# Per-unit schedule of the layer-1 recurrence steps, and new places for the state splits that share the state ring

A Trainium2 kernel in raw Bass, reviewed for correctness before it was run.

## The reference

~~~python
import numpy as np
import jax
import jax.numpy as jnp
def _softmax(x, axis=-1):
    return jax.nn.softmax(x, axis=axis)
def _gelu(x):
    return jax.nn.gelu(x, approximate=True)
def _silu(x):
    return jax.nn.silu(x)
def _sigmoid(x):
    return jax.nn.sigmoid(x)
def _layernorm(x, axis=-1, eps=1e-05):
    m = jnp.mean(x, axis=axis, keepdims=True)
    v = jnp.var(x, axis=axis, keepdims=True)
    return (x - m) / jnp.sqrt(v + eps)
def _scatter_add(tgt, idx, src, axis=0):
    return tgt.at[idx].add(src)
def _segment_sum(src, seg, n):
    return jax.ops.segment_sum(src, seg, n)
kernel_name = 'mk_prb_d2_jaxref_r8_cd10b5'
def setup_inputs(seed: int=0):
    np.random.seed(seed)
    _w = jnp.asarray
    def _L0_attn_setup():
        import jax, jax.numpy as jnp
        import numpy as np
        EPS = 1e-15
        HEAD_DIM = 32
        PAD_VAL = 1.0
        key = jax.random.key(seed)
        k1, k2, k3, k4 = jax.random.split(key, 4)
        B, N, C = (2, 512, 256)
        s = 1.0 / np.sqrt(C).astype(np.float32)
        x = jax.random.normal(k1, (B, N, C), jnp.float32)
        w_qkv = jax.random.normal(k2, (3 * C, C), jnp.float32) * s
        w_proj = jax.random.normal(k3, (C, C), jnp.float32) * s
        b_proj = jax.random.normal(k4, (C,), jnp.float32) * 0.01
        return {'x': x, 'w_qkv': w_qkv, 'w_proj': w_proj, 'b_proj': b_proj}
    _L0_attn_in = _L0_attn_setup()
    def _L0_ffn_setup():
        import jax, jax.numpy as jnp
        import numpy as np
        B, S, D = (2, 256, 256)
        MOE_D = 176
        E = 16
        K = 6
        ALPHA = 0.001
        def _moe_forward(x, gate_w, w_gate, w_up, w_down):
            b, s, d = x.shape
            T = b * s
            h = x.reshape(T, d)
            logits = h @ gate_w.T
            scores = jax.nn.softmax(logits.astype(jnp.float32), axis=-1)
            topk_w, topk_idx = jax.lax.top_k(scores, K)
            cw = jnp.zeros((T, E), jnp.float32)
            cw = cw.at[jnp.arange(T)[:, None], topk_idx].add(topk_w)
            y = jnp.zeros((T, d), x.dtype)
            for e in range(E):
                g = h @ w_gate[e].T
                u = h @ w_up[e].T
                out = jax.nn.silu(g) * u @ w_down[e].T
                y = y + cw[:, e:e + 1].astype(x.dtype) * out
            counts = jnp.sum(jax.nn.one_hot(topk_idx.reshape(b, s * K), E, dtype=jnp.float32), axis=1)
            ce = counts * (E / (s * K))
            scores_bse = scores.reshape(b, s, E)
            aux = jnp.mean(jnp.sum(ce * scores_bse.mean(axis=1), axis=1)) * ALPHA
            return (y.reshape(b, s, d), aux)
        key = jax.random.key(seed)
        ks = jax.random.split(key, 5)
        sd = 1.0 / np.sqrt(D)
        sm = 1.0 / np.sqrt(MOE_D)
        return {'x': jax.random.normal(ks[0], (B, S, D), jnp.float32), 'gate_w': jax.random.normal(ks[1], (E, D), jnp.float32) * sd, 'w_gate': jax.random.normal(ks[2], (E, MOE_D, D), jnp.float32) * sd, 'w_up': jax.random.normal(ks[3], (E, MOE_D, D), jnp.float32) * sd, 'w_down': jax.random.normal(ks[4], (E, D, MOE_D), jnp.float32) * sm}
    _L0_ffn_in = _L0_ffn_setup()
    def _L1_attn_setup():
        import jax, jax.numpy as jnp
        import numpy as np
        DIM = 256
        HIDDEN = 512
        BATCH = 4
        SEQ = 256
        key = jax.random.key(seed)
        ks = jax.random.split(key, 4)
        scale_in = 1.0 / np.sqrt(DIM)
        scale_out = 1.0 / np.sqrt(HIDDEN)
        return {'x': jax.random.normal(ks[0], (BATCH, SEQ, DIM), dtype=jnp.float32), 'W_in': jax.random.normal(ks[1], (HIDDEN, DIM), dtype=jnp.float32) * scale_in, 'b_in': jnp.zeros((HIDDEN,), dtype=jnp.float32), 'W_out': jax.random.normal(ks[2], (DIM, HIDDEN), dtype=jnp.float32) * scale_out, 'b_out': jnp.zeros((DIM,), dtype=jnp.float32), 'gamma': jnp.ones((HIDDEN,), dtype=jnp.float32), 'beta': jnp.zeros((HIDDEN,), dtype=jnp.float32)}
    _L1_attn_in = _L1_attn_setup()
    def _L1_ffn_setup():
        import jax, jax.numpy as jnp
        import numpy as np
        B, S, H = (2, 128, 256)
        E, K, F = (8, 2, 176)
        N_SHARED = 2
        FS = F * N_SHARED
        ROUTED_SCALE = 1.0
        def _swiglu_mlp(x, wg, wu, wd):
            return jax.nn.silu(x @ wg.T) * (x @ wu.T) @ wd.T
        key = jax.random.key(seed)
        ks = jax.random.split(key, 8)
        def w(k, shape, fan_in):
            return jax.random.normal(k, shape, jnp.float32) * (1.0 / np.sqrt(fan_in))
        return {'hidden_states': jax.random.normal(ks[0], (B, S, H), jnp.float32), 'gate_weight': w(ks[1], (E, H), H), 'w_gate': w(ks[2], (E, F, H), H), 'w_up': w(ks[3], (E, F, H), H), 'w_down': w(ks[4], (E, H, F), F), 'sw_gate': w(ks[5], (FS, H), H), 'sw_up': w(ks[6], (FS, H), H), 'sw_down': w(ks[7], (H, FS), FS)}
    _L1_ffn_in = _L1_ffn_setup()
    _d = {'L0_attn_x': _L0_attn_in['x'], 'L0_attn_w_qkv': _L0_attn_in['w_qkv'], 'L0_attn_w_proj': _L0_attn_in['w_proj'], 'L0_attn_b_proj': _L0_attn_in['b_proj'], 'L0_ffn_gate_w': _L0_ffn_in['gate_w'], 'L0_ffn_w_gate': _L0_ffn_in['w_gate'], 'L0_ffn_w_up': _L0_ffn_in['w_up'], 'L0_ffn_w_down': _L0_ffn_in['w_down'], 'L1_attn_W_in': _L1_attn_in['W_in'], 'L1_attn_b_in': _L1_attn_in['b_in'], 'L1_attn_W_out': _L1_attn_in['W_out'], 'L1_attn_b_out': _L1_attn_in['b_out'], 'L1_attn_gamma': _L1_attn_in['gamma'], 'L1_attn_beta': _L1_attn_in['beta'], 'L1_ffn_gate_weight': _L1_ffn_in['gate_weight'], 'L1_ffn_w_gate': _L1_ffn_in['w_gate'], 'L1_ffn_w_up': _L1_ffn_in['w_up'], 'L1_ffn_w_down': _L1_ffn_in['w_down'], 'L1_ffn_sw_gate': _L1_ffn_in['sw_gate'], 'L1_ffn_sw_up': _L1_ffn_in['sw_up'], 'L1_ffn_sw_down': _L1_ffn_in['sw_down']}
    _x0 = _d['L0_attn_x']
    _d['L0_attn_x'] = jax.random.normal(jax.random.fold_in(jax.random.key(seed), 1), (4, 512, 256), dtype=_x0.dtype)
    del _x0
    return _d
def reference(L0_attn_x, L0_attn_w_qkv, L0_attn_w_proj, L0_attn_b_proj, L0_ffn_gate_w, L0_ffn_w_gate, L0_ffn_w_up, L0_ffn_w_down, L1_attn_W_in, L1_attn_b_in, L1_attn_W_out, L1_attn_b_out, L1_attn_gamma, L1_attn_beta, L1_ffn_gate_weight, L1_ffn_w_gate, L1_ffn_w_up, L1_ffn_w_down, L1_ffn_sw_gate, L1_ffn_sw_up, L1_ffn_sw_down):
    def _L0_attn_ref(x, w_qkv, w_proj, b_proj):
        import jax, jax.numpy as jnp
        import numpy as np
        EPS = 1e-15
        HEAD_DIM = 32
        PAD_VAL = 1.0
        B, N, C = x.shape
        d = HEAD_DIM
        h = C // d
        qkv = (x @ w_qkv.T).reshape(B, N, 3, C)
        q, k, v = (qkv[:, :, 0], qkv[:, :, 1], qkv[:, :, 2])
        def to_heads(t):
            return t.reshape(B, N, h, d).transpose(0, 2, 3, 1)
        q = jax.nn.relu(to_heads(q))
        k = jax.nn.relu(to_heads(k))
        v = to_heads(v)
        v_pad = jnp.pad(v, ((0, 0), (0, 0), (0, 1), (0, 0)), constant_values=PAD_VAL)
        vk = jnp.einsum('bhen,bhdn->bhed', v_pad, k)
        out = jnp.einsum('bhed,bhdn->bhen', vk, q)
        out = out[:, :, :-1] / (out[:, :, -1:] + EPS)
        out = out.reshape(B, C, N).transpose(0, 2, 1)
        return out @ w_proj.T + b_proj
    def _L0_ffn_ref(x, gate_w, w_gate, w_up, w_down):
        import jax, jax.numpy as jnp
        import numpy as np
        B, S, D = (2, 256, 256)
        MOE_D = 176
        E = 16
        K = 6
        ALPHA = 0.001
        def _moe_forward(x, gate_w, w_gate, w_up, w_down):
            b, s, d = x.shape
            T = b * s
            h = x.reshape(T, d)
            logits = h @ gate_w.T
            scores = jax.nn.softmax(logits.astype(jnp.float32), axis=-1)
            topk_w, topk_idx = jax.lax.top_k(scores, K)
            cw = jnp.zeros((T, E), jnp.float32)
            cw = cw.at[jnp.arange(T)[:, None], topk_idx].add(topk_w)
            y = jnp.zeros((T, d), x.dtype)
            for e in range(E):
                g = h @ w_gate[e].T
                u = h @ w_up[e].T
                out = jax.nn.silu(g) * u @ w_down[e].T
                y = y + cw[:, e:e + 1].astype(x.dtype) * out
            counts = jnp.sum(jax.nn.one_hot(topk_idx.reshape(b, s * K), E, dtype=jnp.float32), axis=1)
            ce = counts * (E / (s * K))
            scores_bse = scores.reshape(b, s, E)
            aux = jnp.mean(jnp.sum(ce * scores_bse.mean(axis=1), axis=1)) * ALPHA
            return (y.reshape(b, s, d), aux)
        y, _aux = _moe_forward(x, gate_w, w_gate, w_up, w_down)
        return y
    def _L1_attn_ref(x, W_in, b_in, W_out, b_out, gamma, beta):
        import jax, jax.numpy as jnp
        import numpy as np
        DIM = 256
        HIDDEN = 512
        BATCH = 4
        SEQ = 256
        u = jnp.einsum('bsd,hd->bsh', x, W_in) + b_in
        def step(state, u_t):
            s = jnp.tanh(u_t + state * gamma + beta)
            return (s, s)
        init = jnp.zeros((x.shape[0], W_in.shape[0]), dtype=x.dtype)
        _, states = jax.lax.scan(step, init, jnp.swapaxes(u, 0, 1))
        states = jnp.swapaxes(states, 0, 1)
        y = jnp.einsum('bsh,dh->bsd', states, W_out) + b_out
        return y
    def _L1_ffn_ref(hidden_states, gate_weight, w_gate, w_up, w_down, sw_gate, sw_up, sw_down):
        import jax, jax.numpy as jnp
        import numpy as np
        B, S, H = (2, 128, 256)
        E, K, F = (8, 2, 176)
        N_SHARED = 2
        FS = F * N_SHARED
        ROUTED_SCALE = 1.0
        def _swiglu_mlp(x, wg, wu, wd):
            return jax.nn.silu(x @ wg.T) * (x @ wu.T) @ wd.T
        b, s, h = hidden_states.shape
        x = hidden_states.reshape(-1, h)
        T = x.shape[0]
        logits = x.astype(jnp.float32) @ gate_weight.astype(jnp.float32).T
        scores = jax.nn.softmax(logits, axis=-1)
        topk_w, topk_idx = jax.lax.top_k(scores, K)
        topk_w = topk_w / (jnp.sum(topk_w, axis=-1, keepdims=True) + 1e-20)
        topk_w = topk_w * ROUTED_SCALE
        cw = jnp.zeros((T, E), jnp.float32).at[jnp.arange(T)[:, None], topk_idx].add(topk_w)
        g = jax.nn.silu(jnp.einsum('th,efh->tef', x, w_gate)) * jnp.einsum('th,efh->tef', x, w_up)
        expert_out = jnp.einsum('tef,ehf->teh', g, w_down)
        y = jnp.einsum('te,teh->th', cw, expert_out).reshape(b, s, h)
        y = y + _swiglu_mlp(x, sw_gate, sw_up, sw_down).reshape(b, s, h)
        return y
    x = L0_attn_x
    xn = _layernorm(x, axis=-1)
    x = x + _L0_attn_ref(xn, L0_attn_w_qkv, L0_attn_w_proj, L0_attn_b_proj) + _L0_ffn_ref(xn, L0_ffn_gate_w, L0_ffn_w_gate, L0_ffn_w_up, L0_ffn_w_down)
    xn = _layernorm(x, axis=-1)
    x = x + _L1_attn_ref(xn, L1_attn_W_in, L1_attn_b_in, L1_attn_W_out, L1_attn_b_out, L1_attn_gamma, L1_attn_beta) + _L1_ffn_ref(xn, L1_ffn_gate_weight, L1_ffn_w_gate, L1_ffn_w_up, L1_ffn_w_down, L1_ffn_sw_gate, L1_ffn_sw_up, L1_ffn_sw_down)
    return x
_drawn_inputs = setup_inputs
def setup_inputs(seed=0):
    import zlib
    import numpy as np
    out = dict(_drawn_inputs(seed))
    spreads = {'L1_attn_b_in': (0.0, 0.1),
     'L1_attn_b_out': (0.0, 0.1),
     'L1_attn_gamma': (1.0, 0.2),
     'L1_attn_beta': (0.0, 0.1)}
    factors = {'L0_attn_b_proj': 2.816}
    for name, (base, spread) in spreads.items():
        noise = np.random.default_rng([zlib.crc32(name.encode()), seed]).standard_normal(out[name].shape)
        drawn = base * np.exp(spread * noise) if base else spread * noise
        out[name] = jnp.asarray(drawn.astype(out[name].dtype))
    for name, factor in factors.items():
        out[name] = (out[name] * factor).astype(out[name].dtype)
    return out
~~~

## The kernel before

This version passed the check below.

Parts that the change does not touch are left out, as marked.

~~~python
import concourse.bass as bass
from concourse import mybir
from contextlib import ExitStack
P = 128
BATCH, SEQ, DIM = 4, 512, 256
KD = DIM // P
BLOCKS = SEQ // P
COLS = BATCH * P
HEAD = 32
EPS_ATTN = 1e-15
EPS_NORM = 1e-5
EPS_TOPK = 1e-20
FE = 176
E0, K0 = 16, 6
E1, K1, SHARED = 8, 2, 2
CH0 = E0 * FE // P
CH1 = -(-(E1 + SHARED) * FE // P)
CHUNKS = (CH0, CH1)
UNITS0, UNITS1 = FE // CH0, FE // (CH1 - 1)
UNITS_LAST = FE - (CH1 - 1) * UNITS1
UNITS_SHARED = P - E1 * UNITS1
SHARED_LAST = SHARED * FE - (CH1 - 1) * UNITS_SHARED
assert UNITS0 * CH0 == FE and E1 * UNITS_LAST + SHARED_LAST <= min(P, E0 * UNITS_LAST) and E0 * UNITS1 >= P
HIDDEN = 512
KH = HIDDEN // P
LANES = KH * BATCH
W_SCALE = 64.0
H_SCALE = 64.0
Y_DESCALE = 1.0 / (W_SCALE * H_SCALE)
PIECE = 768
QKV, MISC, CHUNK0, REC = 0, 2, 3, 3 + CH0
SLOTS = REC + 3
EARLY = 8
WARM_UP = 16
STEPS = 12
HALF = STEPS // 2
SLOTTED = 6
UNIT_STEPS = {"S": SLOTTED, "R": SLOTTED + 1}
GROUPS = ((0, 1), (2, 3))
CAP = 2 * COLS
TILES = 23
REGION = E1 * CAP + TILES * P
ROWS = P + len(GROUPS) * REGION
FILL_PARTS = (18, 15)
HF = FE // 2
SHARED_ROWS = (120, 120, 112)
assert (len(GROUPS[0]) * COLS * K1 + E1 * (P - 1)) // P <= TILES and sum(SHARED_ROWS) == SHARED * FE
UNITS = ([("S", 0, g) for g in range(3)]
         + [("R", 2 * r // TILES, r) for r in range(len(GROUPS) * TILES // 2)]
         + [("S", j, g) for j in (1, 2, 3) for g in range(3)])
DENSE0 = BLOCKS * CH0
PAIRS_OF_TILES = len(GROUPS) * TILES // 2
assert len(GROUPS) * TILES == 2 * PAIRS_OF_TILES
RING_XG, RING_YG = 4, 16
RING_T = 2 * P
SPLIT_AT = (0, 32, 64)
def build(nc, x, weights, consts, vectors, out):
    f32, f16, bf16, i32 = mybir.dt.float32, mybir.dt.float16, mybir.dt.bfloat16, mybir.dt.int32
    ALU, ACT, AX = mybir.AluOpType, mybir.ActivationFunctionType, mybir.AxisListType
    DS = bass.ds
    xrows = nc.dram_tensor("xrows", [ROWS, 2 * DIM], f16, kind="Internal").ap()
    yrows = nc.dram_tensor("yrows", [ROWS, DIM], f32, kind="Internal").ap()
    parked = [nc.dram_tensor(f"parked{n}", [P, size], f16, kind="Internal").ap()
              for n, size in enumerate(((E1 + SHARED) * 8 * FE, 4 * E1 * DIM))]
    ctx = ExitStack()
    with ctx:
        def sb(name, shape, dt=f32):
            return ctx.enter_context(nc.sbuf_tensor(name, shape, dt))
        def sem(name):
            return ctx.enter_context(nc.semaphore(name))
        W = sb("W", [P, SLOTS, 2, PIECE], f16)
# ... lines 72 to 74 left out
        RING = sb("RING", [P, RING_T, 2 * LANES])
        SH = sb("SH", [P, 2, LANES, P], f16)
# ... lines 77 to 81 left out
        BD = sb("BD", [P, BATCH, 2, P + P // HEAD])
# ... lines 83 to 85 left out
        CS = sb("CS", [P, 2, COLS])
        XR = sb("XR", [P, BATCH, 2 * DIM], f16)
        cwT = sb("cwT", [P, BLOCKS, COLS], bf16)
        cst = sb("cst", [P, 2 * P])
        identb = sb("identb", [P, P], bf16)
        vec = sb("vec", [P, 3 * KH + 2 * KD])
        ubias = sb("ubias", [P, KH])
        unused = sb("unused", [P, 1])
        stats = sb("stats", [P, BATCH, 6])
# ... lines 95 to 111 left out
        seen = sb("seen", [P, E1])
        first_row = sb("first_row", [P, len(GROUPS), E1])
        row_id = sb("row_id", [P, BLOCKS, BATCH, K1], i32)
        share_of = sb("share_of", [P, BLOCKS, K1, BATCH])
# ... lines 116 to 119 left out
        tile_no = sb("tile_no", [P, TILES])
        tile_base = sb("tile_base", [P, len(GROUPS), TILES])
        passed = sb("passed", [P, TILES, E1])
        tile_sum = sb("tile_sum", [P, TILES])
        tile_row = sb("tile_row", [P, len(GROUPS), TILES], i32)
        tile_expert = sb("tile_expert", [P, len(GROUPS), TILES], i32)
        ident, mask = cst[:, 0:P], cst[:, P:2 * P]
        def scratch(n, dt=f32):
# ... lines 128 to 140 left out
        EXPERT = 8 * FE
# ... lines 142 to 148 left out
        DOWN_AT, SPARE_DOWN_AT, YG_AT = 10 * 2 * PIECE, RING_T * 2 * LANES, 16 * 2 * PIECE
# ... lines 150 to 154 left out
        SHARED_DOWN = QKV
        assert (E1 + SHARED) * EXPERT <= DOWN_AT and DOWN_AT + 4 * E1 * DIM <= YG_AT
        XG = [pair[:, n * 2 * COLS:(n + 1) * 2 * COLS].rearrange("p (two c n) -> p two c n", two=2, c=2 * KD)
              for pair in (BD[:, :, :, :].rearrange("p b h e -> p (b h e)").bitcast(f16),
                           CS[:, :, :].rearrange("p a n -> p (a n)").bitcast(f16)) for n in range(2)]
        YG = flat[:, YG_AT:YG_AT + 2 * RING_YG * DIM].bitcast(f32).rearrange("p (g d) -> p g d", g=RING_YG)
        def bank(name):
            return ctx.enter_context(nc.psum_tensor(name, [P, 512], f32))
        G = bank("G")
        U = [bank("U0"), bank("U1")]
        C = bank("C")
        HT = (C, G)
        held_gamma = C[:, 512 - 2 * LANES:512]
        Y = [[bank("Y00"), bank("Y01")], [bank("Y10"), bank("Y11")]]
        SUM = P + 1
        IN_G = 2 * BATCH - 6
# ... lines 171 to 223 left out
        state_done = sem("state_done")
        states_head = sem("states_head")
        states_out = sem("states_out")
        attend_done = sem("attend_done")
# ... lines 228 to 244 left out
        tile_head = sem("tile_head")
        tile_tail = sem("tile_tail")
        tile_down = sem("tile_down")
        tile_y = sem("tile_y")
        y_stored = [sem("y_stored0"), sem("y_stored1")]
        yg_loaded = [sem(f"yg_loaded{n}") for n in range(RING_YG)]
        combined = sem("combined")
        bias_made = sem("bias_made")
        parked_out = [sem("parked_out0"), sem("parked_out1")]
        parked_back = [sem("parked_back0"), sem("parked_back1")]
        shared_added = sem("shared_added")
        CONSTS_MADE = BATCH + 3
        PAIRS = CH0 // 2
        FIRST_TICK = 7
        TICKS0 = (BLOCKS - 1) * PAIRS - FIRST_TICK
        UNITS_HELD = (0, 1, 2, 28, 29)
        def tick_of(j, k):
            return (j - 1) * PAIRS + k - FIRST_TICK
        def loads(j, k):
            if j == 0 and k < (SLOTS - EARLY) // 2:
                return 2, EARLY, 0
            return None
        CHUNK_PIECE = SLOTS
        DOWN_PIECE = CHUNK_PIECE + CH1
        DOWN_EXPERTS = ((0, 3), (3, 6), (6, 8))
        SHARED_PIECE = DOWN_PIECE + 2 * len(DOWN_EXPERTS)
        PAIR_PIECES = {(0, 10): (28, 29), (1, 0): (30, 31, 32, 33), (1, 1): (34, 35, 36, 37), (1, 2): (38, 39, 40, 41),
                       (1, 5): (42,), (1, 6): (43,), (1, 7): (44,), (1, 8): (45,), (1, 9): (46,), (1, 10): (47,),
                       (3, 4): (48,)}
        assert SHARED_PIECE == 48
        SUM_COPY, SUM_TURN, NORM, NORM_TURN, INPUT_A, INPUT_B = 1, 2, 2, 4, 5, 6
        LOGITS, EXP, ROUTE, RANK, TABLE, SCATTER, SPREAD = 5, 6, 7, 9, 10, 10, 10
        QUERY, NUMER = 7, 8
        O_TURN, PROJECT = 0, 2
        FIRST_NUMER, FIRST_O_TURN, FIRST_PROJECT = 1, 2, 3
        EARLY_ROUTE = (1, 3, 5)
        FIRST_SPLIT, FIRST_ATTEND = (2, 2, 3, 3), 8
        def stages(phase):
            j = phase
            own, other = Y[phase % 2], Y[(phase + 1) % 2]
            front = [[] for _ in range(PAIRS)]
            woven = [[] for _ in range(PAIRS)]
            if phase == 0:
                front[FIRST_NUMER].append(("numer", (0, other, (0, 1, 2))))
                front[FIRST_O_TURN].append(("o_turn", (0, other)))
                front[FIRST_PROJECT].append(("project", (0, own)))
                for i, k in enumerate(EARLY_ROUTE):
                    woven[k].append(("route", (i + 1, 0)))
                    front[k + 2].append(("cw_turn", (i + 1, C)))
                front[0].append(("sorter", ()))
                for k in range(PAIRS):
                    front[k].append(("fill", (0, k)))
            else:
# ... lines 298 to 302 left out
                woven[NORM].append(("norm", (phase - 1, 0)))
                woven[NORM + 1].append(("norm", (phase - 1, STEPS)))
                front[NORM_TURN].append(("norm_turn", (r, other)))
                front[NORM_TURN].append(("rows", (phase - 1, 0)))
# ... lines 307 to 315 left out
                woven[RANK].append(("place", (phase - 1, 0)))
                front[SCATTER].append(("scatter", (phase - 1, 0)))
                if phase == 1:
                    for k in range(FILL_PARTS[0] - PAIRS):
                        front[3 + k].append(("fill", (0, PAIRS + k)))
                for part in range(FILL_PARTS[1]):
                    if part // PAIRS == phase - 2:
                        front[part % PAIRS].append(("fill", (1, part)))
                if phase == 2:
                    woven[TABLE].append(("table", (0, 0)))
                if phase > 1:
                    for b in range(1, BATCH):
                        front[b - 1].append(("scatter", (phase - 2, b)))
            if phase < BLOCKS - 1:
                front[QUERY].append(("query", (phase + 1, other)))
                front[NUMER].append(("numer", (phase + 1, other, (0, 1) if phase else (0, 1, 2))))
                front[SPREAD].append(("spread", (phase + 1, other[0] if phase else C)))
            if phase == BLOCKS - 1:
                for c in range(KH):
                    front[FIRST_SPLIT[c]].append(("split_states", (0, c)))
                front[FIRST_ATTEND].append(("attend", (0, other)))
            if phase == 1:
                front[FIRST_TICK].append(("first_tick", ()))
                front[FIRST_TICK].append(("hold_gamma", (phase,)))
            elif 1 < phase:
                front[FIRST_TICK].append(("more_inputs", (phase,)))
            return front, woven
        UNIT_FRONT = {
            0: [("scatter", (2, 1))],
            1: [("scatter", (2, 2))],
            2: [("sum_copy", (3, Y[1])), ("scatter", (2, 3))],
            3: [("sum_turn", (3, Y[1]))],
            5: [("shared_add", (0, Y[0])), ("norm_turn", (7, Y[1]))],
            6: [("logits", (7, Y[1][1]))],
            7: [("inputs", (3, 0, Y[1]))],
            8: [("inputs", (3, 2, Y[1]))],
            9: [("rank", (3, Y[1][1]))],
            10: [("more_inputs", (4,)), ("scatter", (3, 0)), ("scatter", (3, 1))],
            11: [("scatter", (3, 2)), ("scatter", (3, 3))],
            14: [("attend", (1, Y[1]))],
            25: [("attend", (2, Y[1]))],
            28: [("hold_gamma", (BLOCKS,))],
            31: [("shared_add", (1, Y[1]))],
            34: [("shared_add", (2, Y[0]))],
        }
        GATHERS = {**{18 + n: (2 * n, 2 * n + 2) for n in range(8)}, 29: (16, 32)}
        COMBINES = {**{19 + n: (2 * n, 2 * n + 2) for n in range(8)}, 31: (16, 20), 32: (20, 24), 33: (24, 28)}
        UNIT_GAPS = {(5, 3): ("rows", (3, 0)), (5, 5): ("rows", (3, 1)),
                     (7, 0): ("input_copy", (3, 0, Y[1][0])), (7, 2): ("input_copy", (3, 1, Y[1][1])), (6, 4): ("exp", (7,)),
                     (8, 0): ("input_copy", (3, 2, Y[1][0])), (8, 2): ("input_copy", (3, 3, Y[1][1])),
                     **{(1 + c, 3): ("states_head", (1, c)) for c in range(KH)},
                     **{(1 + c, 5): ("states_tail", (1, c)) for c in range(KH)},
                     **{(20 + c, 3): ("states_head", (2, c)) for c in range(KH)},
                     **{(20 + c, 5): ("states_tail", (2, c)) for c in range(KH)},
                     **{(30 + c, 2): ("states_head", (3, c)) for c in range(KH)},
                     **{(30 + c, 4): ("states_tail", (3, c)) for c in range(KH)}}
        COMBINED_BEFORE = (0, 16, 28)
        SORTER_MADE = 6
        UNIT_WOVEN = {3: ("norm", 3, 0, 2), 4: ("norm", 3, 12, 2), 7: ("route", 7, 0, 1), 8: ("route", 7, 6, 1),
                      9: ("place", 3, 0, 1), 10: ("place", 3, 6, 1), 11: ("table", 1, 0, 1), 12: ("table", 1, 6, 1)}
        def run_phase(eng, phase, pair, share, steps=False):
            front, woven = ([[s for s in at if s[0] in share] for at in table] for table in stages(phase))
            kinds = [(0 <= tick_of(phase, k), loads(phase, k), PAIR_PIECES.get((phase, k), ())) for k in range(PAIRS)]
            def cut(k):
                return (k in (0, 1) or front[k] or woven[k] or woven[k - 1] or kinds[k] != kinds[k - 1]
                        or (steps and kinds[k][0]))
            cuts = [k for k in range(PAIRS) if cut(k)] + [PAIRS]
            for a, b in zip(cuts, cuts[1:]):
                for name, args in front[a]:
                    share[name](*args)
                ticks, load, late = kinds[a]
# ... lines 387 to 396 left out
            if name in share:
                share[name](*args)
        def unit_front(u, share):
            for name, args in UNIT_FRONT.get(u, ()):
                if name in share:
                    share[name](*args)
        def after(eng, semaphore, value):
            if not isinstance(value, int) or value > 0:
                eng.wait_ge(semaphore, value)
        def kind(n):
            return UNITS[n - DENSE0][0] if n >= DENSE0 else "D"
        def dense_units(n):
            return sum(1 for m in range(DENSE0, n) if kind(m) == "S") + min(n, DENSE0)
        LATE = DENSE0 + 26
        def steps_to(u):
            return STEPS * TICKS0 + sum(UNIT_STEPS[UNITS[m][0]] for m in range(u))
        def group_of_pair(r):
            return (2 * r + 1) // TILES
        def pairs_of_groups(count, parity):
            return (-(-TILES * count // 2) + 1 - parity) // 2
        def tiles_of(table_):
            return table_[0:1, :, :].rearrange("o g t -> o (g t)")
        def tile_pairs(n):
            return sum(1 for m in range(DENSE0, n) if kind(m) == "R")
        def rows_of(n):
            return P if n < DENSE0 else HF if kind(n) == "R" else SHARED_ROWS[UNITS[n - DENSE0][2]]
        def gated_through(n):
            return (tile_gated, 2 * tile_pairs(n + 1)) if kind(n) == "R" else (gated_done, dense_units(n + 1))
        def tail_through(n):
            if kind(n) == "R":
                return tile_tail, tile_pairs(n + 1)
            if n >= LATE:
                return late_tail, dense_units(n + 1) - dense_units(LATE)
            return htail_done, dense_units(n + 1)
        def staged(piece):
            counts = {SHARED_PIECE: len(shared_rows()) + 1}
            counts.update({DOWN_PIECE + n: len(down_rows(n // 3)) for n in range(SHARED_PIECE - DOWN_PIECE)})
            return 16 * sum(counts.get(p, 1) for p in range(EARLY + piece % 2, piece + 1, 2))
        def shared_rows():
            parts = [(c // 5, c % 5 * UNITS_SHARED, c, E1 * UNITS1, UNITS_SHARED) for c in range(CH1 - 1)]
            return parts + [(2, 3 * UNITS_SHARED, CH1 - 1, E1 * UNITS_LAST, SHARED_LAST)]
        def down_rows(half):
            parts = []
            for c in range(CH1):
                units = UNITS1 if c < CH1 - 1 else UNITS_LAST
                lo, hi = max(c * UNITS1, half * HF), min(c * UNITS1 + units, (half + 1) * HF)
                if lo < hi:
                    parts.append((c, units, lo - c * UNITS1, hi - c * UNITS1, lo - half * HF))
# ... lines 445 to 458 left out
        def out_bias(layer, dh):
            at = 3 * KH + layer * KD + dh
            return vec[:, at:at + 1]
        def spread_slot(phase):
# ... lines 463 to 475 left out
        PRODUCT = P + P // HEAD
        PRODUCTS_OF = ((0, 3), (3, 6), (6, 2 * BATCH))
# ... lines 478 to 483 left out
        def _(sp):
# ... lines 485 to 515 left out
            def load_shared_down():
                buffer, loaded = buffer_of(SHARED_PIECE)
                for g, at, c, first, count in shared_rows():
                    sp.dma_start(buffer[at:at + count, g * DIM:(g + 1) * DIM],
                                 weights[SLOTS + c, first:first + count, 4 * P:PIECE]).then_inc(loaded, 16)
                at = 3 * KH + KD
                with nc.allow_non_contiguous_dma(reason="one row of 256"):
                    sp.dma_start(buffer[SHARED_ROWS[0]:SHARED_ROWS[0] + 1, 0:DIM].rearrange("o (h n) -> o h n", h=KD),
# ... lines 524 to 534 left out
            def load_tiles(r):
                group = group_of_pair(r)
                if r == 0 or group > group_of_pair(r - 1):
                    sp.wait_ge(table_done, 2 * (group + 1))
                    sp.wait_ge(scattered, 16 * K1 * BATCH * len(GROUPS[0]) * (group + 1))
                if r == 0:
                    sp.wait_ge(num_done, 3 * BLOCKS)
# ... lines 542 to 579 left out
        def _(pe):
            def weight(slot, part, off):
                return W[:, DS(slot, 1), part, off:off + P].rearrange("p o n -> p (o n)")
            PRODUCTS = ((0, 0), (0, 1), (1, 0))
# ... lines 584 to 625 left out
            def query(j, pair):
                if j == 0:
                    pe.wait_ge(xtail_done, KD * BLOCKS)
                elif j > 1:
                    pe.wait_ge(u_copied, KH * (j - 1))
                    pe.wait_ge(shifted_done, BLOCKS + j - 1)
                for h in range(2):
# ... lines 633 to 669 left out
            def attend(j, pair):
                pe.wait_ge(states_out, KH * (j + 1))
                onto = j == BLOCKS - 1
                if j == 0:
                    pe.wait_ge(u_copied, KH * (BLOCKS - 1))
                elif j == 1:
                    pe.wait_ge(rank_read, BLOCKS)
                    pe.wait_ge(u_copied, KH * BLOCKS)
                elif j == 2:
                    pe.wait_ge(attended, 4)
# ... lines 680 to 698 left out
            def inputs(j, c0, pair):
                pe.wait_ge(xtail_done, KD * (BLOCKS + j + 1))
                if c0:
                    pe.wait_ge(u_copied, KH * j + c0)
                if j == 0:
                    pe.wait_ge(pieces_split, SLOTS)
# ... lines 705 to 716 left out
            def rank(j, bank_):
# ... lines 718 to 725 left out
                else:
                    pe.wait_ge(u_copied, KH * BLOCKS)
                    pe.wait_ge(shifted_done, 2 * BLOCKS)
                here = chosen[:, :, :].rearrange("p b e -> p (b e)")
# ... lines 730 to 781 left out
            query(0, Y[1])
            pe.wait_ge(sel_made, 2 * len(SPLIT_AT))
            spread(0, C)
            def gate_up(j, c, a):
# ... lines 786 to 817 left out
            def shared_gate_up(n, j, g):
# ... lines 819 to 826 left out
                product(G, 0).then_inc(gate_done, 1)
                pe.wait_ge(*gated_through(n - 1 if kind(n - 1) == "R" else n - 2))
                product(U[a], KD).then_inc(up_done, 1)
            def shared_down(n, j, g):
# ... lines 831 to 876 left out
            def h_turn(n):
                r = tile_pairs(n)
                if r == 0:
                    pe.wait_ge(rank_read, BLOCKS - 1)
                    pe.wait_ge(z_done, steps_to(3))
                pe.wait_ge(silu_done, dense_units(n))
                after(pe, tile_head, r - 1)
# ... lines 884 to 935 left out
        def _(act):
# ... lines 937 to 997 left out
            def input_copy(j, c, bank_):
                act.wait_ge(u_done, KH * j + c + 1)
                if j < 2 and c == 0:
                    act.wait_ge(parked_out[j], 16)
                if j >= 2 and c == 0:
                    act.wait_ge(z_done, P * (j - 1))
                nc.scalar.activation(inputs_of(j, c),
                                     bank_[:, :].rearrange("p (b t) -> p b t", b=BATCH), ACT.Identity,
                                     bias=ubias[:, c:c + 1], scale=1.0 / W_SCALE).then_inc(u_copied, 1)
            def split_states(j, c):
                act.wait_ge(state_done, P * (j + 1))
                after(act, attend_done, 2 * j)
                if c == 0 and wraps(j):
                    nc.scalar.activation(SH[:, 0, :, P - 1], RING[:, 0, ::2], ACT.Copy, scale=H_SCALE)
                nc.scalar.activation(states_held(j, 0, c), states_of(j, c), ACT.Copy, scale=H_SCALE)\
                  .then_inc(states_head, 1)
            def spread(phase, bank_):
                act.wait_ge(spread_done, phase + 1)
# ... lines 1016 to 1025 left out
            share = {"fill": fill, "spread": spread, "norm_turn": norm_turn, "exp": exp, "cw_turn": cw_turn, "query": query,
                     "o_turn": o_turn, "rows": rows,
                     "sum_copy": sum_copy, "inputs": inputs, "split_states": split_states}
            gaps = {"rows": rows, "input_copy": input_copy, "exp": exp, "states_head": split_states}
            for s in reversed(range(CHUNK0)):
                split_early(s)
# ... lines 1032 to 1079 left out
                act.wait_ge(tile_down, r + 1)
                if r < 2:
                    act.wait_ge(y_turned, 2 * BLOCKS)
                after(act, y_stored[r % 2], 32 * (r // 2))
                nc.scalar.activation(yT[r % 2], Y[0][r % 2][:, :], ACT.Copy, scale=Y_DESCALE).then_inc(tile_y, 1)
            def step(tick, i):
                if tick is None:
                    return
                state_at(STEPS * tick + i)
            def state_at(t):
                if t >= SEQ:
                    return
                act.wait_ge(z_done, t + 1)
                nc.scalar.activation(RING[:, (t + 1) % RING_T, ::2], zbuf[:, 1::2], ACT.Tanh).then_inc(state_done, 1)
            def unit_step(u, i):
                state_at(steps_to(u) + i)
                unit_gap(u, i, gaps)
            for phase in range(BLOCKS):
                def pair(k, tick, pieces, late, woven):
                    n = phase * CH0 + 2 * k
                    for a in range(2):
                        step(tick, HALF * a)
                        silu(n + a, a)
                        for i in range(1, HALF - 1):
                            step(tick, HALF * a + i)
                        if a or phase or not isinstance(k, int) or k:
                            h_head(n + a - 1, 1 - a)
                        step(tick, HALF * a + HALF - 1)
                        for piece in late[a * (len(late) // 2):len(late) if a else len(late) // 2]:
                            split_sorted(piece)
                    for a, piece in enumerate(pieces):
                        split_staged(piece, a)
                run_phase(act, phase, pair, share, steps=True)
            def head(n):
                if kind(n) == "R":
                    tile_head_of(n)
                else:
                    h_head(n, n % 2)
            in_front = {name: stage_ for name, stage_ in share.items() if name != "inputs"}
            for u in range(len(UNITS)):
                n = DENSE0 + u
                unit_front(u, in_front)
                unit_step(u, 0)
                if kind(n - 3) == "R":
                    tile_y_of(n - 3)
                unit_step(u, 1)
                if kind(n) == "S":
                    silu(n, n % 2)
                    unit_step(u, 2)
                    unit_step(u, 3)
                    head(n - 1)
                    unit_step(u, 4)
                else:
                    tile_silu_of(n, 0)
                    unit_step(u, 2)
                    head(n - 1)
                    unit_step(u, 3)
                    tile_silu_of(n, 1)
                    unit_step(u, 4)
                for i in range(5, UNIT_STEPS[kind(n)]):
                    unit_step(u, i)
            n = DENSE0 + len(UNITS)
            act.wait_ge(down_done, dense_units(n - 2))
            head(n - 1)
        @block.vector
        def _(dve):
            ordered = [0]
            def mark(ins):
                ordered[0] += 1
                return ins.then_inc(dve_order, 1)
            def settle():
                dve.wait_ge(dve_order, ordered[0])
            def norm(j, part, weaving=True):
                if part in (0, 4, 5, 6, 7, 8, 9, 10, 11):
                    settle()
# ... lines 1155 to 1210 left out
            def logits(r, bank_):
                E = (E0, E1)[r // BLOCKS]
# ... lines 1213 to 1215 left out
                if r:
                    dve.wait_ge(shifted_done, r)
                mark(nc.vector.tensor_reduce(gmax[:, :], lg, AX.X, ALU.max))
                settle()
                nc.vector.tensor_tensor(gexp[:, r % BLOCKS, :, 0:E], lg,
                                        gmax[:, :].unsqueeze(2).broadcast_to([P, BATCH, E]),
                                        ALU.subtract).then_inc(shifted_done, 1)
            def route(r, part):
                layer = r // BLOCKS
                E, K = ((E0, K0), (E1, K1))[layer]
# ... lines 1226 to 1250 left out
                elif part == 2:
                    for b in range(BATCH):
                        mark(nc.vector.max(gtop[:, b, :], gprob[:, b, 0:E]))
                elif part == 3:
                    mark(nc.vector.memset(gtop[:, :, K:8], -1.0))
# ... lines 1256 to 1390 left out
            def first_tick():
                dve.wait_ge(u_copied, KH)
                dve.wait_ge(parked_out[0], 16)
                mark(nc.vector.memset(RING[:, 0, ::2], 0.0))
                settle()
            def more_inputs(blocks):
                dve.wait_ge(u_copied, KH * blocks)
            def split_states(j, c):
                dve.wait_ge(states_head, KH * j + c + 1)
                if c == 0 and wraps(j):
                    nc.vector.scalar_tensor_tensor(out=SH[:, 1, :, P - 1], in0=RING[:, 0, ::2],
# ... lines 1402 to 1414 left out
            def shared_add(j, pair):
                dve.wait_ge(attended, 2 if j == 0 else 2 * (BLOCKS - 1))
                after(dve, combined, COMBINED_BEFORE[j] if j < BLOCKS - 1 else K1 * BATCH * BLOCKS)
                dve.wait_ge(x_added, 2 * (j + 1))
                dve.wait_ge(down_done, dense_units(DENSE0 + UNITS.index(("S", j, 2)) + 1))
                for half in range(2):
                    if j == BLOCKS - 1:
# ... lines 1422 to 1440 left out
            share = {"hold_gamma": hold_gamma, "logits": logits, "route": route, "numer": numer, "o_turn": o_turn,
                     "attend": attend, "place": place, "table": table, "shared_add": shared_add, "sum_turn": sum_turn, "norm": norm, "norm_turn": norm_turn, "first_tick": first_tick,
                     "more_inputs": more_inputs, "split_states": split_states}
            def block_stats(j):
                dve.wait_ge(x_loaded[j], 16)
# ... lines 1446 to 1452 left out
            for j in range(BLOCKS):
# ... lines 1454 to 1462 left out
                else:
# ... lines 1464 to 1466 left out
                    norm_turn(j, Y[1])
            for part in range(STEPS):
                route(0, part)
            logits(BLOCKS - 1, C)
# ... lines 1471 to 1477 left out
            def step(tick, i, held=False):
                if tick is None:
                    return
                scan_at(STEPS * tick + i, held)
            def scan_at(t, held):
                if t >= SEQ:
                    return
# ... lines 1485 to 1519 left out
            for phase in range(BLOCKS):
                def pair(k, tick, pieces, late, woven):
# ... lines 1522 to 1526 left out
                    for a in range(2):
                        step_and(HALF * a)
                        if a or phase or not isinstance(k, int) or k:
                            gated(n + a - 1, 1 - a)
                        for i in range(1, HALF - 1):
                            step_and(HALF * a + i)
                        weighed(phase, n + a, a)
                        step_and(HALF * a + HALF - 1)
                        for piece in late[a * (len(late) // 2):len(late) if a else len(late) // 2]:
                            split_sorted(piece)
                    for a, piece in enumerate(pieces):
                        split_tail(piece, piece, stage[:, a, :])
                run_phase(dve, phase, pair, share, steps=True)
            for u in range(len(UNITS)):
                n = DENSE0 + u
                def unit_step(i):
                    scan_at(steps_to(u) + i, u in UNITS_HELD)
                    if u in UNIT_WOVEN and i < SLOTTED:
                        name, block_, first, each = UNIT_WOVEN[u]
                        for part in range(each):
                            share[name](block_, first + each * i + part)
                    unit_gap(u, i, {"states_tail": split_states})
                unit_front(u, share)
                unit_step(0)
                if u == 0:
                    gated(n - 1, 1)
                if kind(n - 2) == "R":
                    tile_tail_of(n - 2)
                unit_step(1)
                unit_step(2)
                if kind(n) == "R":
                    tile_gated_of(n, 0)
                unit_step(3)
                if kind(n) == "S":
                    gated(n, n % 2)
                    if u < 2:
                        dve.wait_ge(down_done, n - 1)
                        nc.vector.memset(hl[96:P, u, :], 0.0).then_inc(bias_made, 1)
                        nc.vector.memset(hh[96:P, u, :], H_SCALE).then_inc(bias_made, 1)
                unit_step(4)
                if n > LATE:
                    late_tail_of(n - 1)
                if kind(n) == "R":
                    tile_gated_of(n, 1)
                for i in range(5, UNIT_STEPS[kind(n)]):
                    unit_step(i)
                for i in range(*COMBINES.get(u, (0, 0))):
                    combine(i)
            late_tail_of(DENSE0 + len(UNITS) - 1)
            for i in range(COMBINED_BEFORE[2], K1 * BATCH * BLOCKS):
                combine(i)
            shared_add(BLOCKS - 1, Y[1])
        @block.gpsimd
        def _(pool):
            nc.gpsimd.memset(zeros[:, :], 0.0).then_inc(zeros_made, 1)
            def split_tail(s, heads, n):
                scaled = early[:, s * PIECE:(s + 1) * PIECE]
                pool.wait_ge(heads_split, heads + 1)
                nc.gpsimd.tensor_scalar(scaled, scaled, W_SCALE, None, ALU.mult).then_inc(early_scaled, 1)
                pool.wait_ge(early_scaled, n + 1)
# ... lines 1587 to 1593 left out
            for b in range(BATCH):
                nc.gpsimd.tensor_copy(gam[:, :].rearrange("p (c b two) -> p c b two", b=BATCH, two=2)[:, :, b, 1],
                                      vec[:, 0:KH]).then_inc(consts_made, 1)
            nc.gpsimd.tensor_tensor(ubias[:, :], vec[:, KH:2 * KH], vec[:, 2 * KH:3 * KH], ALU.add)\
              .then_inc(consts_made, 1)
            nc.gpsimd.tensor_copy(identb[:, :], ident).then_inc(consts_made, 1)
            nc.gpsimd.memset(sel[:, :], 0.0).then_inc(pool_order, 1)
            pool.wait_ge(pool_order, 1)
            for r, at in enumerate(SPLIT_AT):
# ... lines 1603 to 1608 left out
                nc.gpsimd.affine_select(out=rows, in_=rows, compare_op=ALU.is_ge, fill=0.0, base=UNITS0 - 1,
                                        pattern=[[-1, P]], channel_multiplier=UNITS0).then_inc(sel_made, 1)
            pool.wait_ge(sel_made, 2 * len(SPLIT_AT))
            for n, s in enumerate(range(CHUNK0, EARLY)):
                split_tail(s, s, n + 1)
# ... lines 1614 to 1620 left out
            def sorter():
                before = 1 + len(SPLIT_AT)
                nc.gpsimd.memset(ones_row[:, :], 1.0).then_inc(sorter_made, 1)
                nc.gpsimd.memset(tri[:, :, :], 1.0).then_inc(pool_order, 1)
                nc.gpsimd.iota(row_id[:, 0, 0, 0:1], [[0, 1]], base=0, channel_multiplier=1).then_inc(pool_order, 1)
                nc.gpsimd.iota(tile_expert[:, 0, :], [[1, TILES]], base=0, channel_multiplier=0).then_inc(pool_order, 1)
                for g in range(len(GROUPS)):
                    first = P + g * REGION
                    nc.gpsimd.iota(counted[:, g, :], [[CAP, E1]], base=first, channel_multiplier=0)\
                      .then_inc(pool_order, 1)
                    nc.gpsimd.iota(tile_row[:, g, :], [[P, TILES]], base=first, channel_multiplier=0)\
                      .then_inc(pool_order, 1)
                pool.wait_ge(pool_order, before + 3 + 2 * len(GROUPS))
                nc.gpsimd.affine_select(out=tri[:, 0, :], in_=tri[:, 0, :], compare_op=ALU.is_ge, fill=0.0, base=-1,
                                        pattern=[[1, P]], channel_multiplier=-1).then_inc(sorter_made, 1)
# ... lines 1636 to 1638 left out
            def rows(j, half):
                pool.wait_ge(xr_head, j + 1)
                pair = slice(2 * half, 2 * half + 2)
                nc.gpsimd.tensor_tensor(XR[:, pair, DIM:2 * DIM], xn[:, pair, :], XR[:, pair, 0:DIM], ALU.subtract)\
                  .then_inc(xr_tail, 1)
            def scatter(j, b):
                pool.wait_ge(filled[0], 16 * FILL_PARTS[0])
                pool.wait_ge(row_done, j + 1)
                pool.wait_ge(xr_tail, 2 * (j + 1))
                for k in range(K1):
                    nc.gpsimd.indirect_dma_start(xrows, bass.IndirectOffsetOnAxis(row_id[:, j, b, k:k + 1], 0),
                                                 XR[:, b, :], None).then_inc(scattered, 16)
            share = {"sorter": sorter, "rows": rows, "scatter": scatter}
            def gather(i):
                j, b, k = block_of_gather(i)
# ... lines 1654 to 1668 left out
            def store_tiles(r):
# ... lines 1670 to 1673 left out
                for t in range(2):
                    row = pool.value_load(rows[:, 2 * r + t:2 * r + t + 1], min_val=P, max_val=ROWS - P)
                    nc.gpsimd.dma_start(yrows[DS(row, P), :], yT[r % 2][:, t * DIM:(t + 1) * DIM])\
                      .then_inc(y_stored[r % 2], 16)
            for u in range(len(UNITS)):
                n = DENSE0 + u
                if kind(n - 1) != "R" and n <= LATE:
                    h_tail(n - 1, (n - 1) % 2)
                unit_front(u, share)
                for i in range(SLOTTED):
                    unit_gap(u, i, {"rows": rows})
                if u >= 3 and kind(n - 3) == "R":
# ... lines 1686 to 1688 left out
def kernel(**inputs):
# ... lines 1690 to 1747 left out
    aps = [nc.dram_tensor(n, v.shape, f32, kind="ExternalInput").ap() for n, v in arrays.items()]
    out = nc.dram_tensor("out", x.shape, f32, kind="ExternalOutput").ap()
# ... lines 1750 to 1753 left out
~~~

## The change

The 200 recurrence steps left after the dense phases are no longer spread as six per shared unit and seven per routed unit. A table `UNIT_STEPS` gives each unit its own count: fewer where the norm and row work is woven in, more later, none in the last three units. The splits of the states into fp16 head and tail are moved to match: block 0's are spread over phase 3, half of block 1's now run at the end of phase 3, and blocks 2 and 3 follow the new times at which their states are ready. The wait for the last inputs and the set of units using the held gamma move along.

~~~diff
--- before.py
+++ after.py
@@ -34,9 +34,8 @@
 WARM_UP = 16
 STEPS = 12
 HALF = STEPS // 2
 SLOTTED = 6
-UNIT_STEPS = {"S": SLOTTED, "R": SLOTTED + 1}
 GROUPS = ((0, 1), (2, 3))
 CAP = 2 * COLS
 TILES = 23
 REGION = E1 * CAP + TILES * P
@@ -47,8 +46,10 @@
 assert (len(GROUPS[0]) * COLS * K1 + E1 * (P - 1)) // P <= TILES and sum(SHARED_ROWS) == SHARED * FE
 UNITS = ([("S", 0, g) for g in range(3)]
          + [("R", 2 * r // TILES, r) for r in range(len(GROUPS) * TILES // 2)]
          + [("S", j, g) for j in (1, 2, 3) for g in range(3)])
+UNIT_STEPS = (6, 6, 6, 4, 4, 4, 6, 6, 6, 8, 8, 8, 8, 8, 7, 7, 7, 7, 6, 6, 6, 6, 6, 6, 6, 6, 6, 6, 6, 6, 6, 6, 0, 0, 0)
+assert len(UNIT_STEPS) == len(UNITS)
 DENSE0 = BLOCKS * CH0
 PAIRS_OF_TILES = len(GROUPS) * TILES // 2
 assert len(GROUPS) * TILES == 2 * PAIRS_OF_TILES
 RING_XG, RING_YG = 4, 16
@@ -256,9 +257,9 @@
         CONSTS_MADE = BATCH + 3
         PAIRS = CH0 // 2
         FIRST_TICK = 7
         TICKS0 = (BLOCKS - 1) * PAIRS - FIRST_TICK
-        UNITS_HELD = (0, 1, 2, 28, 29)
+        UNITS_HELD = (0, 1, 2, 28, 29, 30, 31)
         def tick_of(j, k):
             return (j - 1) * PAIRS + k - FIRST_TICK
         def loads(j, k):
             if j == 0 and k < (SLOTS - EARLY) // 2:
@@ -277,9 +278,9 @@
         QUERY, NUMER = 7, 8
         O_TURN, PROJECT = 0, 2
         FIRST_NUMER, FIRST_O_TURN, FIRST_PROJECT = 1, 2, 3
         EARLY_ROUTE = (1, 3, 5)
-        FIRST_SPLIT, FIRST_ATTEND = (2, 2, 3, 3), 8
+        FIRST_SPLIT, FIRST_ATTEND = (2, 3, 7, 7), 8
         def stages(phase):
             j = phase
             own, other = Y[phase % 2], Y[(phase + 1) % 2]
             front = [[] for _ in range(PAIRS)]
@@ -333,8 +334,10 @@
             if phase == BLOCKS - 1:
                 for c in range(KH):
                     front[FIRST_SPLIT[c]].append(("split_states", (0, c)))
                 front[FIRST_ATTEND].append(("attend", (0, other)))
+                for c in range(2):
+                    front[FIRST_ATTEND + 1 + c].append(("split_states", (1, c)))
             if phase == 1:
                 front[FIRST_TICK].append(("first_tick", ()))
                 front[FIRST_TICK].append(("hold_gamma", (phase,)))
             elif 1 < phase:
@@ -349,10 +352,11 @@
             6: [("logits", (7, Y[1][1]))],
             7: [("inputs", (3, 0, Y[1]))],
             8: [("inputs", (3, 2, Y[1]))],
             9: [("rank", (3, Y[1][1]))],
-            10: [("more_inputs", (4,)), ("scatter", (3, 0)), ("scatter", (3, 1))],
+            10: [("scatter", (3, 0)), ("scatter", (3, 1))],
             11: [("scatter", (3, 2)), ("scatter", (3, 3))],
+            12: [("more_inputs", (4,))],
             14: [("attend", (1, Y[1]))],
             25: [("attend", (2, Y[1]))],
             28: [("hold_gamma", (BLOCKS,))],
             31: [("shared_add", (1, Y[1]))],
@@ -362,14 +366,16 @@
         COMBINES = {**{19 + n: (2 * n, 2 * n + 2) for n in range(8)}, 31: (16, 20), 32: (20, 24), 33: (24, 28)}
         UNIT_GAPS = {(5, 3): ("rows", (3, 0)), (5, 5): ("rows", (3, 1)),
                      (7, 0): ("input_copy", (3, 0, Y[1][0])), (7, 2): ("input_copy", (3, 1, Y[1][1])), (6, 4): ("exp", (7,)),
                      (8, 0): ("input_copy", (3, 2, Y[1][0])), (8, 2): ("input_copy", (3, 3, Y[1][1])),
-                     **{(1 + c, 3): ("states_head", (1, c)) for c in range(KH)},
-                     **{(1 + c, 5): ("states_tail", (1, c)) for c in range(KH)},
-                     **{(20 + c, 3): ("states_head", (2, c)) for c in range(KH)},
-                     **{(20 + c, 5): ("states_tail", (2, c)) for c in range(KH)},
-                     **{(30 + c, 2): ("states_head", (3, c)) for c in range(KH)},
-                     **{(30 + c, 4): ("states_tail", (3, c)) for c in range(KH)}}
+                     (0, 5): ("states_head", (1, 2)), (1, 1): ("states_tail", (1, 2)),
+                     (1, 5): ("states_head", (1, 3)), (2, 1): ("states_tail", (1, 3)),
+                     **{(15 + c, 4): ("states_head", (2, c)) for c in range(KH)},
+                     **{(15 + c, 5): ("states_tail", (2, c)) for c in range(KH)},
+                     (32, 0): ("states_head", (3, 0)), (32, 2): ("states_tail", (3, 0)),
+                     (32, 3): ("states_head", (3, 1)), (32, 4): ("states_tail", (3, 1)),
+                     (33, 0): ("states_head", (3, 2)), (33, 2): ("states_tail", (3, 2)),
+                     (33, 3): ("states_head", (3, 3)), (33, 4): ("states_tail", (3, 3))}
         COMBINED_BEFORE = (0, 16, 28)
         SORTER_MADE = 6
         UNIT_WOVEN = {3: ("norm", 3, 0, 2), 4: ("norm", 3, 12, 2), 7: ("route", 7, 0, 1), 8: ("route", 7, 6, 1),
                       9: ("place", 3, 0, 1), 10: ("place", 3, 6, 1), 11: ("table", 1, 0, 1), 12: ("table", 1, 6, 1)}
@@ -408,9 +414,9 @@
         def dense_units(n):
             return sum(1 for m in range(DENSE0, n) if kind(m) == "S") + min(n, DENSE0)
         LATE = DENSE0 + 26
         def steps_to(u):
-            return STEPS * TICKS0 + sum(UNIT_STEPS[UNITS[m][0]] for m in range(u))
+            return STEPS * TICKS0 + sum(UNIT_STEPS[:u])
         def group_of_pair(r):
             return (2 * r + 1) // TILES
         def pairs_of_groups(count, parity):
             return (-(-TILES * count // 2) + 1 - parity) // 2
@@ -1091,9 +1097,10 @@
                     return
                 act.wait_ge(z_done, t + 1)
                 nc.scalar.activation(RING[:, (t + 1) % RING_T, ::2], zbuf[:, 1::2], ACT.Tanh).then_inc(state_done, 1)
             def unit_step(u, i):
-                state_at(steps_to(u) + i)
+                if i < UNIT_STEPS[u]:
+                    state_at(steps_to(u) + i)
                 unit_gap(u, i, gaps)
             for phase in range(BLOCKS):
                 def pair(k, tick, pieces, late, woven):
                     n = phase * CH0 + 2 * k
@@ -1135,9 +1142,9 @@
                     head(n - 1)
                     unit_step(u, 3)
                     tile_silu_of(n, 1)
                     unit_step(u, 4)
-                for i in range(5, UNIT_STEPS[kind(n)]):
+                for i in range(5, max(SLOTTED, UNIT_STEPS[u])):
                     unit_step(u, i)
             n = DENSE0 + len(UNITS)
             act.wait_ge(down_done, dense_units(n - 2))
             head(n - 1)
@@ -1539,9 +1546,10 @@
                 run_phase(dve, phase, pair, share, steps=True)
             for u in range(len(UNITS)):
                 n = DENSE0 + u
                 def unit_step(i):
-                    scan_at(steps_to(u) + i, u in UNITS_HELD)
+                    if i < UNIT_STEPS[u]:
+                        scan_at(steps_to(u) + i, u in UNITS_HELD)
                     if u in UNIT_WOVEN and i < SLOTTED:
                         name, block_, first, each = UNIT_WOVEN[u]
                         for part in range(each):
                             share[name](block_, first + each * i + part)
@@ -1567,9 +1575,9 @@
                 if n > LATE:
                     late_tail_of(n - 1)
                 if kind(n) == "R":
                     tile_gated_of(n, 1)
-                for i in range(5, UNIT_STEPS[kind(n)]):
+                for i in range(5, max(SLOTTED, UNIT_STEPS[u])):
                     unit_step(i)
                 for i in range(*COMBINES.get(u, (0, 0))):
                     combine(i)
             late_tail_of(DENSE0 + len(UNITS) - 1)
~~~

## The check

The check is the build for the chip, then a run in the instruction-level simulator with its race detector on. The run must end, and the outputs must be finite and agree with the reference within bounds. The ways it can end:

A. it passes
B. a data race: two accesses to the same memory (SBUF, PSUM or DRAM) that nothing orders, a PSUM bank conflict among them
C. a semaphore race: a wait that different increments can meet, or an increment or clear that is not ordered with a wait and can change what the wait sees
D. deadlock or hang: instructions wait on each other for ever, whether the build finds the cycle, the simulator stops, or the run times out
E. NaN or inf turns up in an output or on the way
F. wrong values: finite, but they differ from the reference by more than the check allows
G. a read of memory that was never written or still holds another tile's data, or an access out of bounds
H. the build refuses the kernel: no space, an operand or instruction that the hardware rules do not allow, or a check of the builder such as low-precision accumulation
I. the chip stops the program with an error

## The review, before the run

**Step counts.** `TICKS0 = 3*11 - 7 = 26`, so the dense phases run t = 0..311. The table has 35 entries, equal to `len(UNITS)`, and sums to 18+12+18+40+28+84 = 200. The scan therefore ends at t = 511 in unit 31. ACT and DVE both guard with `i < UNIT_STEPS[u]` and both loop to `max(SLOTTED, UNIT_STEPS[u])`, so `z_done` and `state_done` stay matched. Units with 4 or 0 steps still visit gaps 0..5. Safe.

**Inputs.** `steps_to(12)` = 384, so `more_inputs(4)` in front of unit 12 comes exactly before block 3 is first read. The copies of block 3 wait for `z_done` of 256. Safe.

**Blocks 1 to 3.**
- Block 1 sits in slots 129..255 and 0. It is split from phase 3 pair 9 (t = 288) to unit 2. Its first overwrite is t = 384. Safe.
- Block 2 is complete after t = 383 (end of unit 11). It is split in units 15..18, behind `attend(1)` at unit 14 and before `attend(2)` at unit 25. Safe.
- Block 3 is complete after unit 31 and split in units 32 and 33. Safe.
- `states_head` counts keep the order of (j, c), and each tail's gap follows its head's. `SH` is guarded by `after(act, attend_done, 2 * j)`. No cycle of waits found.

**Held gamma.** Units 30 and 31 are shared units after the last routed one, and `hold_gamma` runs at unit 28. `PE` still waits for `steps_to(3)` = 330. No conflicting user of bank C is visible.

**Block 0, the least trusted place.** `FIRST_SPLIT` is now `(2, 3, 7, 7)`. The ring has `RING_T = 2 * P` = 256 slots, and `state_at(t)` writes `RING[:, (t + 1) % RING_T, ::2]`. Block 0's states lie in slots 1..128, and t = 256 writes slot 1 again.

In phase 3 pair k has tick 15 + k. Pair 6 is tick 21, which is t = 252..263. When the front of pair 7 is reached, t = 256..263 have already replaced s_0..s_7 in slots 1..8, for every lane. Only then are `split_states(0, 2)` and `split_states(0, 3)` issued. With the old `(2, 2, 3, 3)` the last split came at t = 216, well clear.

Nothing holds back the overwrite. `state_at` waits only for `z_done`, and no wait ties state 256 to these two block 0 splits. The head and tail thus take block 2's states for the first 8 positions of hidden chunks 2 and 3. Those 8 tokens of each batch would come out wrong by several tenths.

**Does the race detector see it first?** The split waits `act.wait_ge(state_done, P * (j + 1))`, which is 128 for j = 0. That covers the writes up to t = 127, the ones the split was meant to read.

The newer writes up to t = 262 are covered indirectly, if the elided scan makes each z wait for the preceding state. ACT's state 263 waited for a z that itself needed state 262.

State 263 is the last step of pair 6 (`step(tick, HALF * a + HALF - 1)`) and writes slot 8. No visible ACT wait requires `state_done >= 264` before the split reads slot 8. This is a read after write on one pipelined engine with no completion wait.

The file treats such pairs as needing a wait everywhere: `settle()` on DVE, `pool_order` on GpSimd, and this very `state_done` wait by ACT on its own increments. The Trainium skill's VectorE page likewise says program order does not make a same-engine read after write safe. A detector that holds ACT to this stops here, before outputs are compared. If it takes program order as enough, the same place gives wrong finite values.

The DVE tail read adds no second race. It follows `states_head`, and the state 264 write waits for a z issued after the tails.

No shape, dtype or space changes, and no memory is read unwritten.

Chances: A 4, B 55, C 1, D 3, E 1, F 34, G 1, H 1, I 0.

Forecast: B.

## The result

The version failed with a data race.

~~~text
RaceCondition: Single-core race (core 0)
READ(RING) without proper synchronization with prior op WRITE(RING) which is Activation instruction #620, but this READ is only synchronized with Activation instructions through #618.
Prior Instruction I-10264 : ACT Activation wait:S[z_done]>=264 out=[dt.float32@RING_set+256:[[8192, 128], [2, 16]]] in=[dt.float32@zbuf_set+1:[[32, 128], [2, 16]], 0, 1, 0] func=ActivationFunctionType.Tanh  update:S[state_done]++1
Current Instruction I-10266 : ACT Activation wait:S[state_done]>=128 out=[dt.float16@SH_set+1024:[[4096, 128], [1, 512]]] in=[dt.float32@RING_set+48:[[8192, 128], [2, 4], [32, 128]], 0, 64, 0] func=ActivationFunctionType.Copy  update:S[states_head]++1
~~~

## The repair

A later version passed the same check. Against the failing version:

~~~diff
--- before.py
+++ after.py
@@ -273,19 +273,19 @@
                        (1, 5): (42,), (1, 6): (43,), (1, 7): (44,), (1, 8): (45,), (1, 9): (46,), (1, 10): (47,),
                        (3, 4): (48,)}
         assert SHARED_PIECE == 48
         SUM_COPY, SUM_TURN, NORM, NORM_TURN, INPUT_A, INPUT_B = 1, 2, 2, 4, 5, 6
         LOGITS, EXP, ROUTE, RANK, TABLE, SCATTER, SPREAD = 5, 6, 7, 9, 10, 10, 10
         QUERY, NUMER = 7, 8
         O_TURN, PROJECT = 0, 2
         FIRST_NUMER, FIRST_O_TURN, FIRST_PROJECT = 1, 2, 3
         EARLY_ROUTE = (1, 3, 5)
-        FIRST_SPLIT, FIRST_ATTEND = (2, 3, 7, 7), 8
+        FIRST_SPLIT, FIRST_ATTEND = ((2, 9), (2, 10), (3, 2), (3, 3)), 8
         def stages(phase):
             j = phase
             own, other = Y[phase % 2], Y[(phase + 1) % 2]
             front = [[] for _ in range(PAIRS)]
             woven = [[] for _ in range(PAIRS)]
             if phase == 0:
                 front[FIRST_NUMER].append(("numer", (0, other, (0, 1, 2))))
                 front[FIRST_O_TURN].append(("o_turn", (0, other)))
                 front[FIRST_PROJECT].append(("project", (0, own)))
@@ -325,21 +325,22 @@
                 if phase == 2:
                     woven[TABLE].append(("table", (0, 0)))
                 if phase > 1:
                     for b in range(1, BATCH):
                         front[b - 1].append(("scatter", (phase - 2, b)))
             if phase < BLOCKS - 1:
                 front[QUERY].append(("query", (phase + 1, other)))
                 front[NUMER].append(("numer", (phase + 1, other, (0, 1) if phase else (0, 1, 2))))
                 front[SPREAD].append(("spread", (phase + 1, other[0] if phase else C)))
+            for c, (at, k) in enumerate(FIRST_SPLIT):
+                if at == phase:
+                    front[k].append(("split_states", (0, c)))
             if phase == BLOCKS - 1:
-                for c in range(KH):
-                    front[FIRST_SPLIT[c]].append(("split_states", (0, c)))
                 front[FIRST_ATTEND].append(("attend", (0, other)))
                 for c in range(2):
                     front[FIRST_ATTEND + 1 + c].append(("split_states", (1, c)))
             if phase == 1:
                 front[FIRST_TICK].append(("first_tick", ()))
                 front[FIRST_TICK].append(("hold_gamma", (phase,)))
             elif 1 < phase:
                 front[FIRST_TICK].append(("more_inputs", (phase,)))
             return front, woven
~~~

## Why

**The fault.** `FIRST_SPLIT, FIRST_ATTEND = (2, 3, 7, 7), 8` puts block 0's splits of chunks 2 and 3 in front of pair 7 of phase 3. By then the ring has begun to overwrite block 0.

`RING_T = 2 * P` gives 256 slots, and `state_at` writes `RING[:, (t + 1) % RING_T, ::2]`. Block 0, t = 0..127, fills slots 1..128, and t = 256 returns to slot 1. `tick_of(3, k)` is `(3 - 1) * 11 + k - 7 = 15 + k`. Pair 6 is tick 21 and runs t = 252..263, so eight states, t = 256..263, are issued into slots 1..8 before the front of pair 7.

**The message.** The prior instruction waits for `S[z_done]>=264`. Since `state_at` waits for `t + 1`, it is t = 263. Its output `RING_set+256` is slot 256 / 32 = 8, as `264 % 256` gives.

The current instruction writes `SH_set+1024`. A chunk takes 4 × 128 = 512 elements there, so it is chunk 2. It reads from `RING_set+48`, which is slot 1 plus 16 elements, or two chunks of 8. It takes 128 slots at step 32. In slot 8 it reads elements 272, 274, 276 and 278, which lie in the written row 256, 258, ..., 286. It is the head of `split_states(0, 2)`.

Its only wait shown is `S[state_done]>=128`, from `act.wait_ge(state_done, P * (j + 1))`. That covers the states the split was meant to read, but not t = 263. The words "only synchronized with Activation instructions through #618" fit an indirect chain: t = 263 waited for a z which itself needed state 262. The scan lines are elided, so this reading of #618 is an inference.

**Two defects in one place.** By that inference the missing order concerns slot 8. Slots 1..7, which raised no report here, also hold states 256..262 by then instead of 0..6. Even a fully ordered read would take block 2's values for the first eight positions of chunks 2 and 3. Raising the wait to `state_done >= 264` might quiet this report, but would leave the wrong data (not run).

**The repair.** `FIRST_SPLIT` becomes `((2, 9), (2, 10), (3, 2), (3, 3))`. The ticks are 13, 14, 17 and 18, so the splits come before t = 156, 168, 204 and 216. All are after t = 127 and well before t = 256. At each of them the wait for 128 covers every state written by then to the slots read.

What removes the fault is the move of chunks 2 and 3 from pair 7 to pairs 2 and 3. It cures the fault: the split reads block 0 while it is still there.

Chunks 0 and 1 go to the end of phase 2, but at phase 3 pairs 2 and 3 (t = 204 and 216) they were already in time. Their move spreads the work. The new loop `for c, (at, k) in enumerate(FIRST_SPLIT)` is the plumbing that lets a split sit in another phase. The block 1 splits behind `FIRST_ATTEND`, `UNIT_STEPS` and `UNIT_GAPS` are unchanged by the repair, so they did not cause this failure.

**Not settled.** The detector stopped the run, so the wrong values were not seen. The old `(2, 2, 3, 3)` passed with the old step table. With the new one it is not run, though the step times up to t = 311 are the same.

## On a chip

Yes: by the code's own slot arithmetic, the two splits would take states 256..262, and state 263 or a stale value in slot 8, for block 0's first eight positions of chunks 2 and 3, giving finite wrong values without an error. How slot 8 itself comes out is not shown; the Trainium skill's VectorE page reports stale same-engine reads, but for other operand pairs. None of this was run on a chip.

## The review in hindsight

The review was right, down to the two instructions. The deciding step placed the front of pair 7 at t = 264 against a ring of 256 slots: "t = 256..263 have already replaced s_0..s_7 in slots 1..8". The second step chose between a race and wrong values. It followed the indirect order up to state 262 and found that only "State 263 is the last step of pair 6" was left without a wait. The tool names that write and a read of slot 8.

One closing line is thinner than it looks: "The DVE tail read adds no second race." It names the state 264 write but not the state 263 write to slot 8, which the tail also reads and for which it rests on `states_head`. Whether `states_head` orders that write depends on how the detector treats completion order on ACT, and the run stopped before it could show this. The size "several tenths" was likewise an estimate that no run checked.

## What to carry to other kernels

When a reader of a ring is moved later in a schedule, work out the step at which each slot it reads is written again, and compare that with the last step issued before its new place. A wait for a lower bound such as `state_done >= 128` speaks for the arrival of the data; it does not prove that the data is still there. By itself it also does not order newer writes of the same engine, and the race detector reported such a pair although both instructions stood in order on ACT. Prefer moving the reader back before the overwrite to raising the wait, since a higher wait orders the read without bringing the old data back; then check what orders the overwrite after the moved read.
